# A change to a kernel

A Trainium2 kernel in raw Bass. Each change is traced through the code before it is run; then its result is given, and at the end why.

## The inputs

From the reference program:

~~~python
kernel_name = 'mk_prb_d1_jaxref_r4_2dd148'
~~~

The reference program's inputs, by name, type and shape:

~~~text
L0_attn_x: float32 [4, 1024, 256]
L0_attn_Wq: float32 [256, 256]
L0_attn_bq: float32 [256]
L0_attn_Wk: float32 [256, 256]
L0_attn_bk: float32 [256]
L0_attn_Wv: float32 [256, 256]
L0_attn_bv: float32 [256]
L0_attn_Wo: float32 [256, 256]
L0_attn_bo: float32 [256]
L0_ffn_router_w: float32 [16, 256]
L0_ffn_router_b: float32 [16]
L0_ffn_w1: float32 [1024, 256]
L0_ffn_b1: float32 [1024]
L0_ffn_w2: float32 [256, 1024]
L0_ffn_b2: float32 [256]
~~~

## The kernel

This version passes the check below. Parts that the changes do not touch are left out, as marked.

~~~python
from contextlib import ExitStack
import numpy as np
import concourse.bass as bass
from concourse import mybir
F32 = mybir.dt.float32
BF16 = mybir.dt.bfloat16
I32 = mybir.dt.int32
ALU = mybir.AluOpType
ACT = mybir.ActivationFunctionType
AX = mybir.AxisListType
P = 128
B, T, D = 4, 1024, 256
H, HD = 16, 16
F, NBLK, TOPK = 1024, 16, 4
NT = T // P
KB = D // P
FB = F // P
GH = 4
NG = H // GH
GROUPS = B * NG
HALF = 512
QTR = 256
VW = HD + 1
OW = 32
NTERM = 6
NPIECE = 3
KROWS = NTERM * HD
SROWS = KROWS + NPIECE
# ... lines 29 to 31 left out
LOWEST = -3e38
EPS = 1e-5
SCALE = 1.0 / float(HD) ** 0.5
# ... lines 35 to 40 left out
UNITS = [(c, j) for c in range(2) for j in range(NT) if j * P < (c + 1) * HALF]
NU = len(UNITS)
# ... lines 43 to 45 left out
BANKS, P_COLS, STACKS = 7, 2304, 3
MOST = 4
RUNS = ((0, 1, 2, 3), (4, 5, 6, 7), (8, 9, 10, 11))
AHEAD = NU * GH + 8
# ... lines 50 to 55 left out
def diagonal(c, j):
    return j * P >= c * HALF
def hid(b, q, *blocks):
    return [("hid", b, q, m) for m in blocks]
def ffn(b, *tiles):
    return [("ffn", b, t, part) for t in tiles for part in range(2)]
# ... lines 62 to 69 left out
COST = {"hid": 2 * 4 * QTR, "masked": 2 * 4 * QTR + QTR, "ffn": FB // 2 * 4 * D, "proj": KB * 4 * HALF, "v": KB * 4 * (D + NBLK),
        "xnT": 4 * 2 * P, "chosenT": NT * P, "out": 4 * 4 * D, "outl": 3 * 4 * D, "maxT": P, "bo": KB * 4 * D}
ON_S = ("xnT", "proj", "v", "hid")
# ... lines 73 to 79 left out
def group_work(b, g):
    more = b + 1 < B
    w = []
    if g == 0:
# ... lines 84 to 86 left out
        else:
            w += after(0, hid(b, 2, *range(FB)) + ffn(b, 4))
        if more:
            w += after(8 if b else 9, xnT_of(b + 1, 0, 1, 2, 3) + proj(b + 1, (0, 0), (0, 1)))
    elif g == 1:
        if more:
            w += after(0, proj(b + 1, (1, 0)))
        if b:
            w += after(2, ffn(b, 0))
        if more:
            w += after(3, proj(b + 1, (1, 1)))
        if b:
            w += after(4, ffn(b, 1) + hid(b, 1, *range(FB)) + ffn(b, 2))
        else:
            w += after(4, ffn(b, 5) + hid(b, 3, 0, 1, 2, 3, 4, 5))
        if more:
            w += after(9, proj(b + 1, (2, 0)))
    elif g == 2:
        if more:
            w += after(0, proj(b + 1, (2, 1)))
        if b:
            w += after(1, ffn(b, 3) + hid(b, 2, 0, 1))
# ... lines 109 to 112 left out
        if b:
            w += after(6, hid(b, 2, 2, 3, 4, 5, 6, 7) + ffn(b, 4, 5))
        else:
            w += after(7, ffn(b, 6))
    else:
        if more:
            w += after(0, values_of(b + 1, *range(NT)))
        if b:
            w += after(0, hid(b, 3, *range(FB)) + ffn(b, 6, 7))
            if not more:
                w += after(9, out_of(b, 0, 1))
        else:
            w += after(6, ffn(b, 7))
    return w
# ... lines 127 to 132 stand in the diff
        w = width(u % NU) // P
        first = min(range(len(owner) - w + 1), key=lambda i: (max(owner[i:i + w]), sum(owner[i:i + w])))
        if u >= 0:
            at.append(first * P)
            over.append(max(owner[first:first + w]))
        owner[first:first + w] = [u] * w
    return at, over
PROBS_AT, PROBS_OVER = regions()
READ = {"ffn": 810, "maxT": 500, "chosenT": 1500, "out": 1450, "outl": 800, "bo": 900,
# ... lines 142 to 148 stand in the diff
        "low": 5100, "xn": 1580, "bias": 5700}
CHAIN = ("sin", "cos", "add", "high", "rest", "mid", "low")
RELOAD = 60000
NORMALISED = {0: 1, 3: 2, 7: 3}
def arrange():
    order, bank, before = [], {}, {}
    clock, free, user, reader = 0, [0] * BANKS, [None] * BANKS, [None] * BANKS
    ready = {"scalar": 0, "vector": 0}
    maxima = [("max", n, j) for n in range(GROUPS) for j in range(NU * GH)]
    scored, maxed, summed, exps, begun = 0, 0, 0, {}, False
# ... lines 159 to 163 left out
    def pool_work(ready, *works):
        pool_todo.extend((ready, what) for what in works)
    def pump():
        nonlocal pool_free
        while pool_todo and pool_free <= clock:
            able = [todo for todo in pool_todo if todo[0] <= clock]
# ... lines 170 to 179 left out
    def engine_of(kind):
        return "scalar" if kind in ON_S or kind == "score" else "vector"
    def may_fill(kind):
        engine = engine_of(kind)
        held = sum(reader[i] == engine and free[i] > clock for i in range(BANKS))
        return min(free) <= clock and held < MOST
    def fill(what, columns):
        nonlocal clock
        at = min(range(BANKS), key=lambda i: free[i])
        clock = max(clock, free[at]) + columns
        if user[at] is not None:
            before[what] = user[at]
        bank[what], user[at], reader[at] = at, what, engine_of(what[0])
        return at
    def read(what, at, columns):
        engine = engine_of(what[0])
        ready[engine] = max(ready[engine], clock + LATE) + columns
        free[at] = ready[engine] + FREED
    def do_max():
        nonlocal maxed, wide
        what = maxima[maxed]
        i, c, w = MAXU[what[2] // GH]
        order.append(what)
        wide = w > P
        maxed += 1
        read(what, fill(what, w), 5 * w // 2 + (160 if i > 3 and c == 0 else 310))
        n, k = (maxed - 1) // (NU * GH), (maxed - 1) % (NU * GH) + 1
        if k in (4 * GH, NU * GH):
            pool_work(ready["vector"], ("split", n, 0 if k == 4 * GH else 1))
    def do_score(n, k, h):
        nonlocal scored, wide
# ... lines 211 to 218 stand in the diff
        return summed + sum(len(run) for run in RUNS if at in run)
    def do_norm():
        chore = next(chore for chore in chores if chore[2][0] == "norm")
        chores.remove(chore)
        chores.insert(0, (0, 0, chore[2]))
        do_chore()
    def do_run():
        nonlocal summed, clock
# ... lines 227 to 229 left out
        clock = max(clock, exps[stop * GH], values_free if summed % NU in (0, 4) else 0) + 500
        for u in range(summed, stop):
            order.append(("pv", u))
            clock += 4 * width(u % NU)
        summed = stop
        if stop % NU in (0, 4):
            chores.append((clock, scored + 8, ("norm", (stop - 1) // NU, 0 if stop % NU else 1)))
    def work_ready(what):
        return what[0] != "ffn" or what[1] == 0 or gated.get((what[1], what[2] // 2, 2 * what[3] + 1), clock + 1) <= clock
    def do_work(works):
        nonlocal clock, wide
        what = works.pop(0)
        while not work_ready(what):
            clock += 50
# ... lines 244 to 246 left out
        if what[0] == "ffn":
            at = fill(what[:3], COST["ffn"])
            free[at] = clock + 4000
# ... lines 250 to 252 left out
            while not work_ready(what):
                clock += 50
                pump()
            order.append(what)
            clock += COST["ffn"]
            read(what, at, READ["ffn"])
            wide = True
            return 2 * COST["ffn"]
        read(what, fill(what, cost(what)), READ[what[0]])
        if what[0] == "chosenT":
            gates[what[1]] = ready["vector"] + GATES
        elif what[0] == "hid" and what[1] and what[3] % 2:
            pool_work(max(ready["scalar"], gates.get(what[1], 0)), ("gate", what[1], what[2], what[3] // 2))
        if what[0] == "out" and what[1] + 1 < B and what[2] % 2:
            pool_work(ready["vector"] + RELOAD, ("bias", what[1] + 1, what[2] // 2))
        if what[0] == "proj" and what[3] == 1 and scored:
            chores.append((ready["scalar"] + FREED, scored + 8, ("turn",) + what[1:3]))
        elif what[0] == "v" and what[2] == NT - 1 and scored:
            chores.append((ready["scalar"] + FREED, scored + 5, ("route", what[1])))
            chores.append((ready["scalar"] + FREED, scored + 9, ("found", what[1])))
        return cost(what)
    def chore_ready():
        able = [chore for chore in chores if chore[0] <= clock]
        return able and (ready["vector"] <= clock or any(due <= scored for _, due, _ in able))
    def do_chore():
        nonlocal values_free
        able = [chore for chore in chores if chore[0] <= clock]
        late = [chore for chore in able if chore[1] <= scored]
        chore = (late or able)[0]
# ... lines 282 to 285 left out
        what = chore[2]
        order.append(what)
        ready["vector"] = max(ready["vector"], clock)
        if what[0] == "norm":
            values_free = ready["vector"] + CHORE["norm"] + FREED
        ready["vector"] += CHORE[what[0]]
        if what[0] == "turn":
            pool_work(ready["vector"], *((step,) + what[1:] for step in CHAIN))
        elif what[0] == "newton" and not any(chore[2] == what for chore in chores):
            pool_work(ready["vector"], *(("xn", what[1], t) for t in range(NT)))
    def turn_ready():
        return bool(to_turn) and split.get(to_turn[0], clock + 1) <= clock
    def do_turn():
        work = to_turn.pop(0)
        do_work([("maxT",) + work])
        placed[work] = ready["vector"] + PLACE
    def max_ready():
        return maxed < len(maxima) and maxed < scored + AHEAD and may_fill("max")
    def wide_max_ready():
        return max_ready() and MAXU[maxima[maxed][2] // GH][2] > P
    def score_ready(n, k):
        if k in (0, 4) and placed.get((n, k // 4), clock + 1) > clock:
            return False
        return may_fill("score")
# ... lines 310 to 313 left out
    pool_work(clock + 40000, *((step, 0, r) for r in (2, 3) for step in CHAIN[3:]))
    works = ffn(0, 0, 1) + hid(0, 1, *range(FB)) + ffn(0, 2, 3)
    while maxed < 16 or not score_ready(0, 0):
# ... lines 317 to 323 left out
        else:
            clock += 50
    for n in range(GROUPS):
        later = group_work(n // NG, n % NG)
        if n in NORMALISED:
            b = NORMALISED[n]
            steps = [("stats", b, t) for t in range(NT)] + [("variance", b), ("guess", b)] + [("newton", b)] * NEWTON
            chores.extend((clock, scored + 2 * j + 2, what) for j, what in enumerate(steps))
# ... lines 332 to 337 stand in the diff
                stop = run_end()
                share = total * (i + 1) / (NU * GH)
                run_ready = scored >= stop * GH
                due = n * NU + k >= stop + 1 or PROBS_OVER[n * NU + k] >= summed
                may_work = works and may_fill(works[0][0]) and work_ready(works[0])
                pump()
                if chore_ready():
                    do_chore()
                if turn_ready():
                    do_turn()
                elif run_ready and (due or exps[stop * GH] <= clock):
# ... lines 349 to 360 left out
                else:
                    clock += 50
        while works:
            do_work(works)
    for what in LAST:
        if what == "run":
            do_run()
        elif what == "norm":
            do_norm()
        else:
            do_work([what])
    pool.extend(what for _, what in pool_todo)
    return order, bank, before, pool
LAST = ["run", "norm"] + [("outl", t) for t in range(NT // 2, NT)]
ORDER, BANK, BEFORE, POOL_ORDER = arrange()
# ... lines 376 to 387 stand in the diff
        def sem(name):
            return ctx.enter_context(nc.semaphore(name))
        banks = ctx.enter_context(nc.psum_tensor("banks", [P, BANKS, HALF], F32))
        o_bank = ctx.enter_context(nc.psum_tensor("o_bank", [P, HALF], F32))
        x_sb = sb("x_sb", [P, NT, D])
        xnT = sb("xnT", [P, 2, KB, T])
        acc = sb("acc", [P, NT, D])
        wq_sb = sb("wq_sb", [P, KB, D])
# ... lines 396 to 400 left out
        bqk_sb = sb("bqk_sb", [P, 2, KB])
        bv_sb = sb("bv_sb", [P, KB])
        rb_sb = sb("rb_sb", [P, NBLK])
        bo_sb = sb("bo_sb", [P, D])
        b1_sb = sb("b1_sb", [P, FB])
        cos_sb = sb("cos_sb", [P, T])
        sin_sb = sb("sin_sb", [P, T])
        ident = sb("ident", [P, P])
# ... lines 409 to 414 stand in the diff
        k_st = sb("k_st", [P, STACKS, GH, T], BF16)
        v_sb = sb("v_sb", [P, 2, NT, H, VW])
        probs = sb("probs", [P, GH, P_COLS])
        hT = sb("hT", [P, FB, QTR])
        rope_sb = sb("rope_sb", [P, 2, 2, T])
        yT = rope_sb[:, 0]
        wo_last = x_sb[:, 0, :]
        sel = gates[0:NBLK, 1, 0:FB // 2, :].rearrange("p a (c m) -> p (a c) m", m=P)
        o_norm = sb("o_norm", [P, 2, HALF])
# ... lines 424 to 426 left out
        chosenT = sb("chosenT", [NBLK, T], BF16)
# ... lines 428 to 438 left out
        recip = sb("recip", [P, HALF // 32])
# ... lines 440 to 454 left out
        mask_in = sem("mask_in")
# ... lines 456 to 462 left out
        s_fill = sem("s_fill")
        s_out = sem("s_out")
        m_fill = sem("m_fill")
        m_out = sem("m_out")
# ... lines 467 to 478 left out
        stacked = [sem(f"stacked{i}") for i in range(STACKS)]
# ... lines 480 to 500 left out
        def _(sp):
            for u in range(NT // 2):
                t = slice(2 * u, 2 * u + 2)
                sp.dma_start(x_sb[:, t, :], x_rows[0][:, t, :]).then_inc((*x_pair_in, x_in)[u], 16)
                if u == 1:
                    sp.dma_start(ident[:], ident_c).then_inc(ident_in, 16)
# ... lines 507 to 510 left out
            sp.dma_start(cos_sb[:], cos_c).then_inc(rope_in, 16)
            sp.dma_start(sin_sb[:], sin_c).then_inc(rope_in, 16)
            sp.dma_start(wv_sb[:, :, 0:D], wvT.rearrange("(k p) n -> p k n", p=P)).then_inc(wv_in, 16)
            sp.dma_start(wv_sb[:, :, D:D + NBLK], rwT.rearrange("(k p) n -> p k n", p=P)).then_inc(wv_in, 16)
            sp.dma_start(rb_sb[:], rb.partition_broadcast(P)).then_inc(bias_in, 16)
            sp.dma_start(bo_sb[:], bo.partition_broadcast(P)).then_inc(bias_in, 16)
            sp.dma_start(b2_sb, b2.partition_broadcast(P)).then_inc(bias_in, 16)
            sp.dma_start(b1_sb[:], b1).then_inc(bias_in, 16)
            sp.dma_start(bv_sb[:], bv).then_inc(bias_in, 16)
# ... lines 520 to 525 stand in the diff
            def term_rows(b, r, t):
                return term_scratch[b % 2, r, :, :, t].rearrange("c d n -> (c d) n")
            def load_acc(b, h):
                if b:
                    sp.wait_ge(stored[h], b * 16)
                t = slice(h * NT // 2, (h + 1) * NT // 2)
                sp.dma_start(acc[:, t, :], x_rows[b][:, t, :]).then_inc(acc_in[h], 16)
            def load_x(b):
                sp.wait_ge(s_out, S_COUNT["xnT", b - 1, NT // 2 - 1])
                sp.dma_start(x_sb[:], x_rows[b]).then_inc(x_in, 16)
            def store_out(b, h):
                sp.wait_ge(m_out, M_COUNT["out", b, 2 * h + 1])
# ... lines 538 to 551 left out
            def load_first_stack():
                for qk, stack in enumerate((q_st, k_st)):
                    sp.wait_ge(first_out[qk], NTERM * 16)
                    heads = term_scratch[0, qk, 0:GH]
# ... lines 556 to 559 left out
                    for t in range(NTERM):
                        if (Q_PIECE, K_PIECE)[r % 2][t] == piece:
                            sp.dma_start(term_rows(b, r, t), pieces[:, r % 2, piece, :]).then_inc(
                                pieces_out[r // 2], 16)
            def load_stacks(n):
                if n >= GROUPS:
                    return
                b, g = n // NG, n % NG
# ... lines 568 to 574 stand in the diff
            def place_maxima(n, half):
                if n >= GROUPS:
                    return
                sp.wait_ge(m_out, M_COUNT["maxT", n, half])
                if n:
                    sp.wait_ge(max_rows[half], n * 16)
                sp.dma_start(max_scratch[half], max_pcT[:, half, :]).then_inc(max_out[half], 16)
                sp.wait_ge(max_out[half], (n + 1) * 16)
                sp.dma_start(q_st[KROWS:SROWS, n % STACKS, :, half * HALF:(half + 1) * HALF],
                             max_scratch[half].rearrange("(k c i) m -> k c (i m)", k=NPIECE, c=GH)).then_inc(
                                 max_rows[half], 16)
            def store_chosen(b):
                if b >= 3:
                    for buffer in range(2):
                        sp.wait_ge(gates_in[buffer], (b - 2) * 2 * 32)
                sp.wait_ge(m_out, M_COUNT["chosenT", b])
                sp.dma_start(gate_scratch[b % 2], chosenT[:]).then_inc(chosen_out, 16)
            def load_gates(b, q):
                if b == 1 and q == 1:
                    sp.wait_ge(s_out, S_COUNT["hid", 0, 3, FB - 1])
                elif b > 1 or q > 1:
                    sp.wait_ge(gated, (b * 4 + q - 5) * FB // 2)
                if q == 0:
                    sp.wait_ge(chosen_out, b * 16)
                tokens = slice(q * QTR, (q + 1) * QTR)
                for i in range(2):
                    rows = gate_scratch[b % 2].rearrange("(m i) t -> i m t", i=2)[i, :, tokens]
                    sp.dma_start(gates[i * 64:(i + 1) * 64, q % 2], rows.partition_broadcast(64)).then_inc(
                        gates_in[q % 2], 16)
            def store_y(n, c):
# ... lines 605 to 608 left out
                sp.dma_start(y_scratch[b % 2, n % NG, :, c * HALF:(c + 1) * HALF], o_norm[:, c, :]).then_inc(y_out[c], 16)
            def load_y(b, c, first, stop):
                sp.wait_ge(y_out[c], (b * NG + stop) * 16)
                sp.wait_ge(low_done, chain(min(b + 1, B - 1), 2))
                if b:
                    sp.wait_ge(m_fill, M_COUNT["out", b - 1, 3])
                at = first % 2 * GH * HD
                values = y_scratch[b % 2, first:stop, :, c * HALF:(c + 1) * HALF]
                values = values.rearrange("g (h v) q -> (g h) v q", h=GH)[:, 0:HD, :]
                sp.dma_start(yT[at:at + (stop - first) * GH * HD, first // 2, c * HALF:(c + 1) * HALF],
# ... lines 619 to 627 left out
            load_stacks(1)
            place_maxima(0, 0)
            store_pieces(0, 2)
            for b in range(B):
                n = b * NG
                more = b + 1 < B
                place_maxima(n, 1)
                if b == 0:
# ... lines 636 to 649 stand in the diff
                    load_acc(b, 1)
                if b + 2 < B:
                    load_x(b + 2)
                elif not more:
                    sp.wait_ge(s_out, S_COUNT["xnT", B - 1, NT // 2 - 1])
                    sp.dma_start(wo_last, wo_last_c).then_inc(wo_last_in, 16)
                place_maxima(n + 1, 1)
                if b:
                    load_gates(b, 2)
# ... lines 659 to 667 left out
                if b:
                    load_gates(b, 3)
# ... lines 670 to 690 left out
            for u in range(2, 4):
                sp.wait_ge(m_out, M_COUNT["outl", 2 * u + 1])
# ... lines 693 to 697 left out
        def _(pool):
            def rotate(step, b, r):
# ... lines 700 to 705 left out
                else:
                    pool.wait_ge(rotated, chain(b, r) * 2)
                    nc.gpsimd.tensor_tensor(y, y, y2, ALU.add).then_inc(roped, 1)
# ... lines 709 to 729 left out
            def gate(b, q, pair):
                pool.wait_ge(s_out, S_COUNT["hid", b, q, 2 * pair + 1])
# ... lines 732 to 741 left out
            def split_maxima(n, half):
                if n == 0 and half == 0:
                    pool.wait_ge(pad_set, 7)
                pool.wait_ge(m_out, M_COUNT["max", n, (NU if half else 4) * GH - 1])
                if n:
                    pool.wait_ge(m_out, M_COUNT["maxT", n - 1, half])
# ... lines 748 to 759 left out
            def add_biases(b, h):
                t = slice(h * NT // 2, (h + 1) * NT // 2)
                pool.wait_ge(acc_in[h], b * 16 + 16)
                nc.gpsimd.tensor_tensor(acc[:, t, :], acc[:, t, :], bo_sb[:, None, :].broadcast_to([P, NT // 2, D]),
                                        ALU.add).then_inc(acc_ready[h], 1)
# ... lines 765 to 772 left out
            nc.gpsimd.memset(k_st[KROWS:P, :, :, :], 1.0).then_inc(ones_set, 1)
            pool.wait_ge(ones_set, 2)
            pool.wait_ge(bias_in, 16 * 5)
            nc.gpsimd.tensor_copy(bv_wide, bv_sb[:, :, None].broadcast_to([P, KB, P])).then_inc(bv_spread, 1)
            pool.wait_ge(chosen_ready, 1)
            pool.wait_ge(m_out, M_COUNT["bo",])
            nc.gpsimd.tensor_tensor(bo_sb[:], bo_sb[:], b2_sb, ALU.add).then_inc(ones_set, 1)
# ... lines 780 to 800 left out
        def _(act):
            def filled(*what):
                act.wait_ge(s_fill, S_COUNT[what])
                return banks[:, BANK[what], :]
            def first_high_piece(r, c):
                half = slice(c * HALF, (c + 1) * HALF)
# ... lines 807 to 809 left out
            def first_mid_piece(r, c):
                half = slice(c * HALF, (c + 1) * HALF)
# ... lines 812 to 814 left out
            def take_xnT(b, u):
                t = slice(2 * u * P, 2 * (u + 1) * P)
                bank = filled("xnT", b, u)
                nc.scalar.activation(xnT[:, b % 2, :, t], bank.rearrange("p (k n) -> p k n", k=KB),
                                     ACT.Copy).then_inc(s_out, 1)
            def take_projection(b, r, c):
                mb, qk = r // 2, r % 2
                y, _ = rope_pair(r)
                bank = filled("proj", b, r, c)
# ... lines 824 to 828 left out
                nc.scalar.activation(y[:, c * HALF:(c + 1) * HALF], bank, ACT.Identity,
                                     bias=bqk_sb[:, qk, mb:mb + 1]).then_inc(s_out, 1)
            def take_v(b, t):
                bank = filled("v", b, t)
                nc.scalar.activation(v_sb[:, b % 2, t, :, 0:HD], bank[:, 0:D].rearrange("p (h d) -> p h d", h=H),
                                     ACT.Copy)
                nc.scalar.activation(raw_logits[:, t, :], bank[:, D:D + NBLK], ACT.Copy).then_inc(s_out, 1)
            def hidden(b, q, m):
                if m == 0 and (b or q):
                    act.wait_ge(m_fill, M_COUNT[("ffn", b, 2 * q - 1) if q else ("ffn", b - 1, NT - 1)])
                nc.scalar.activation(hT[:, m, :], filled("hid", b, q, m)[:, 0:QTR], ACT.Relu,
                                     bias=b1_sb[:, m:m + 1]).then_inc(s_out, 1)
            def exp(n, k, h):
                c, j = UNITS[k]
                w = (c + 1) * HALF - max(c * HALF, j * P)
# ... lines 844 to 851 stand in the diff
                elif what[0] == "proj":
                    take_projection(*what[1:])
                elif what[0] == "v":
                    take_v(*what[1:])
                elif what[0] == "hid":
                    hidden(*what[1:])
            act.wait_ge(pad_set, 1)
            nc.scalar.activation(warm[:, 1:2], warm[:, 0:1], ACT.Exp)
# ... lines 860 to 882 left out
            for what in STEPS:
                if what[0] == "score":
# ... lines 885 to 888 left out
        def _(pe):
            def free_bank(*what):
                if what in BEFORE:
                    if BEFORE[what] in S_COUNT:
                        pe.wait_ge(s_out, S_COUNT[BEFORE[what]])
                    else:
                        pe.wait_ge(m_out, M_COUNT[BEFORE[what]])
                return banks[:, BANK[what], :]
            def turn_x(b, u):
                pe.wait_ge(xn_ready, b * NT + 2 * u + 2)
                bank = free_bank("xnT", b, u)
                for k in range(KB):
                    for i in range(2):
                        at = (2 * k + i) * P
                        last = nc.tensor.transpose(bank[:, at:at + P], x_sb[:, 2 * u + i, k * P:(k + 1) * P], ident[:])
                last.then_inc(s_fill, 1)
            def project(b, r, c):
                mb, w = r // 2, (wq_sb, wk_sb)[r % 2]
                if r == 0:
                    pe.wait_ge(s_out, S_COUNT["xnT", b, 2 * c + 1])
                bank = free_bank("proj", b, r, c)
                for k in range(KB):
                    last = nc.tensor.matmul(bank, w[:, k, mb * P:(mb + 1) * P],
                                            xnT[:, b % 2, k, c * HALF:(c + 1) * HALF],
                                            start=(k == 0), stop=(k == KB - 1))
                last.then_inc(s_fill, 1)
            def values(b, t):
                bank = free_bank("v", b, t)
                for k in range(KB):
                    last = nc.tensor.matmul(bank[:, 0:D + NBLK], xnT[:, b % 2, k, t * P:(t + 1) * P], wv_sb[:, k, :],
                                            start=(k == 0), stop=(k == KB - 1))
                last.then_inc(s_fill, 1)
            def turn_chosen(b):
                pe.wait_ge(chosen_ready, b + 1)
                bank = free_bank("chosenT", b)
                for t in range(NT):
                    last = nc.tensor.transpose(bank.bitcast(BF16)[0:NBLK, t * P:(t + 1) * P], chosen[:, t, :], identb[:])
                last.then_inc(m_fill, 1)
            def hidden(b, q, m):
                bank = free_bank("hid", b, q, m)
                tokens = slice(q * QTR, (q + 1) * QTR)
                for k in range(KB):
                    last = nc.tensor.matmul(bank[:, 0:QTR], w1_sb[:, k, m * P:(m + 1) * P], xnT[:, b % 2, k, tokens],
                                            start=(k == 0), stop=(b > 0 and k == KB - 1))
                if b == 0:
                    if q == 0 and m == 0:
                        pe.wait_ge(m_out, M_COUNT["chosenT", 0])
                    last = nc.tensor.matmul(bank[:, 0:QTR], sel[:, m, :], chosenT[:, tokens], start=False, stop=True)
                last.then_inc(s_fill, 1)
            def ffn_tile(b, t, part):
                bank = free_bank("ffn", b, t) if part == 0 else banks[:, BANK["ffn", b, t], :]
                for m in range(part * FB // 2, (part + 1) * FB // 2):
                    if t % 2 == 0 and b == 0:
                        pe.wait_ge(s_out, S_COUNT["hid", b, t // 2, m])
                    elif t % 2 == 0 and m % 2 == 0:
                        pe.wait_ge(gated, (b * 4 + t // 2 - 4) * FB // 2 + m // 2 + 1)
                    last = nc.tensor.matmul(bank[:, 0:D], hT[:, m, t % 2 * P:(t % 2 + 1) * P], w2_sb[:, m, :],
                                            start=(m == 0), stop=(m == FB - 1))
                if part == 1:
                    last.then_inc(m_fill, 1)
            def max_unit(n, k, h):
                at = n % STACKS
                if k == 0 and h == 0:
                    pe.wait_ge(stacked[at], (n // STACKS + 1) * STACK_INC)
                i, c, w = MAXU[k]
                bank = free_bank("max", n, k * GH + h)
                nc.tensor.matmul(bank[:, 0:w], q_st[0:KROWS, at, h, i * P:(i + 1) * P],
                                 k_st[0:KROWS, at, h, c * HALF:c * HALF + w], start=True, stop=True).then_inc(m_fill, 1)
            def turn_maxima(n, half):
                pe.wait_ge(max_pcs, 2 * n + half + 1)
                bank = free_bank("maxT", n, half)
                nc.tensor.matmul(bank[:, 0:P], max_pc[:, half, :], identb[:], start=True, stop=True).then_inc(m_fill, 1)
            def biases():
# ... lines 962 to 964 left out
                for k in range(KB):
                    last = nc.tensor.matmul(bank[:, 0:D], bv_wide[:, k, :], wo_sb[:, k, :], start=(k == 0),
                                            stop=(k == KB - 1))
                last.then_inc(m_fill, 1)
            def out_tiles(b, u):
# ... lines 970 to 972 left out
                for i in range(2):
                    t = 2 * u + i
                    for k in range(KB):
                        last = nc.tensor.matmul(bank[:, i * D:(i + 1) * D], yT[:, k, t * P:(t + 1) * P],
                                                wo_sb[:, k, :], start=(k == 0), stop=(k == KB - 1))
                last.then_inc(m_fill, 1)
# ... lines 979 to 985 left out
            def last_out(t):
# ... lines 987 to 990 left out
                    pe.wait_ge(normed, 2 * GROUPS + i // 2)
                nc.tensor.matmul(banks[:, BANK["outl", t], 0:D], o_norm[:, 1, i * P:(i + 1) * P], wo_last, start=False,
                                 stop=True).then_inc(m_fill, 1)
            def score(n, k, h):
                c, j = UNITS[k]
                at = n % STACKS
                q0 = max(c * HALF, j * P)
                w = (c + 1) * HALF - q0
# ... lines 999 to 1015 stand in the diff
                    last = nc.tensor.matmul(o_bank[h * OW:h * OW + VW, q0:HALF], v_sb[:, b % 2, j, g * GH + h, :],
                                            probs[:, h, PROBS_AT[u]:PROBS_AT[u] + HALF - q0], start=(j == 0),
                                            stop=(j == 4 * c + 3), tile_position=(0, h * OW))
                last.then_inc(pv_done, 1)
            def work(what):
                if what[0] == "xnT":
                    turn_x(*what[1:])
                elif what[0] == "proj":
# ... lines 1024 to 1030 left out
                elif what[0] == "ffn":
# ... lines 1032 to 1037 left out
                    out_tiles(*what[1:])
            pe.wait_ge(pad_set, 2)
            for _ in range(WARM):
                nc.tensor.matmul(banks[:, BANKS - 1, :], pieces[:, 0, 0, 0:P], pieces[:, 0, 0, 0:HALF], start=True, stop=True)
            pe.wait_ge(ident_in, 16)
            for what in FIRST:
                if what == ("proj", 0, 0, 0):
                    pe.wait_ge(wqk_in, 32)
# ... lines 1046 to 1052 stand in the diff
            pe.wait_ge(ones_set, 2)
            for what in STEPS:
                if what == ("ffn", 0, 0, 0):
                    pe.wait_ge(w2_in, 16)
                if what == ("pv", 0):
                    pe.wait_ge(pad_set, 7)
                if what[0] == "score":
                    score(*what[1:])
# ... lines 1061 to 1071 left out
        def _(dve):
            ln_steps = [0]
            steps = [0]
            def filled(*what):
                dve.wait_ge(m_fill, M_COUNT[what])
                return banks[:, BANK[what], :]
# ... lines 1078 to 1093 left out
            def ln_variance(first, stop):
# ... lines 1095 to 1099 left out
                ln_link(nc.vector.tensor_scalar(var[:, first:stop], mv[:, first:stop, 1], EPS, None, ALU.add))
            def ln_guess(first, stop):
                t = slice(first, stop)
                ln_link(nc.vector.tensor_scalar(guess[:, t], var[:, t].bitcast(I32), 1, None, ALU.logical_shift_right))
                ln_link(nc.vector.tensor_scalar(rstd[:, t].bitcast(I32), guess[:, t], -1.0, RSQRT_MAGIC,
                                                ALU.mult, ALU.add))
            def ln_newton(first, stop):
# ... lines 1107 to 1109 left out
                ln_link(nc.vector.scalar_tensor_tensor(rstd[:, t], square[:, t], 1.5, rstd[:, t], ALU.add, ALU.mult))
# ... lines 1111 to 1118 left out
            def turn_halves(b, r):
# ... lines 1120 to 1122 left out
                dve.wait_ge(s_out, S_COUNT["proj", b, r, 1])
                nc.vector.stream_shuffle(y2, y, [p ^ (HD // 2) for p in range(32)]).then_inc(turned, 1)
            def first_rotation(r, c):
                half = slice(c * HALF, (c + 1) * HALF)
                y, y2 = (x[:, half] for x in rope_pair(r))
                dve.wait_ge(s_out, S_COUNT["proj", 0, r, c])
# ... lines 1129 to 1131 left out
                nc.vector.tensor_tensor(y, y, y2, ALU.add).then_inc(first_rope, 1)
            def first_remainder(r, c):
                half = slice(c * HALF, (c + 1) * HALF)
# ... lines 1135 to 1137 left out
            def first_low_piece(r, c):
                half = slice(c * HALF, (c + 1) * HALF)
# ... lines 1140 to 1143 left out
            def route_logits(b):
                dve.wait_ge(s_out, S_COUNT["v", b, NT - 1])
                link(nc.vector.tensor_tensor(logits[:, :, 0:NBLK], raw_logits[:],
                                             rb_sb[:, None, :].broadcast_to([P, NT, NBLK]), ALU.add))
                for t in range(NT):
                    last = nc.vector.max(top8[:, t, :], logits[:, t, 0:NBLK])
                link(last)
            def route_top(b):
                link(nc.vector.tensor_copy(top4[:, :, 0:TOPK], top8[:, :, 0:TOPK]))
                for t in range(NT):
                    last = nc.vector.match_replace(marked[:, t, :], top4[:, t, :], logits[:, t, :], -LOWEST)
                link(last)
                nc.vector.tensor_tensor(chosen[:], marked[:, :, 0:NBLK], logits[:, :, 0:NBLK],
                                        ALU.not_equal if b else ALU.is_equal).then_inc(chosen_ready, 1)
            def take_chosen(b):
                bank = filled("chosenT", b)
                if b == 1:
                    dve.wait_ge(s_out, S_COUNT["hid", 0, 3, FB - 1])
                elif b:
                    dve.wait_ge(chosen_out, (b - 1) * 16)
                nc.vector.tensor_copy(chosenT[:], bank.bitcast(BF16)[0:NBLK, :]).then_inc(m_out, 1)
            def max_unit(n, k, h):
                i, c, w = MAXU[k]
                half, at = i // 4, i % 4
                if c == 1:
                    dve.wait_ge(m_out, M_COUNT["max", n, (4 + at) * GH + h])
                bank = filled("max", n, k * GH + h)
                to = row_max[:, n % 2, half, h, at:at + 1]
                if half and c == 0:
                    ins = nc.vector.tensor_reduce(part_max[:, h, at:at + 1], bank[:, 0:w], AX.X, ALU.max)
                else:
                    least = part_max[:, h, at:at + 1] if half else LOWEST
# ... lines 1176 to 1181 stand in the diff
                    dve.wait_ge(max_out[half], n * 16)
                nc.vector.tensor_copy(max_pcT[:, half, :], bank[0:NPIECE * GH * 4, 0:P]).then_inc(m_out, 1)
            def add_ffn(b, t):
                bank = filled("ffn", b, t)
                dve.wait_ge(acc_ready[t // 4], b + 1)
                nc.vector.tensor_tensor(acc[:, t, :], acc[:, t, :], bank[:, 0:D], ALU.add).then_inc(m_out, 1)
            def take_biases():
                bank = filled("bo")
                nc.vector.tensor_tensor(bo_sb[:], bo_sb[:], bank[:, 0:D], ALU.add).then_inc(m_out, 1)
            def normalise(n, c):
                dve.wait_ge(pv_done, n * NU + (NU if c else 4))
# ... lines 1193 to 1197 left out
                link(nc.vector.tensor_tensor(heads[:, :, 0:HD], heads[:, :, 0:HD],
                                             recip[:, :, None].broadcast_to([P, HALF // OW, HD]), ALU.mult))
# ... lines 1200 to 1202 left out
            def normalise_last():
                n = GROUPS - 1
                dve.wait_ge(pv_done, GROUPS * NU)
# ... lines 1206 to 1209 left out
                for part in range(2):
                    q = slice(part * QTR // OW, (part + 1) * QTR // OW)
                    link(nc.vector.tensor_tensor(heads[:, q, 0:HD], heads[:, q, 0:HD],
                                                 recip[:, q, None].broadcast_to([P, QTR // OW, HD]), ALU.mult))
                    q = slice(part * QTR, (part + 1) * QTR)
                    nc.vector.transpose(o_norm[:, 1, q], o_bank[:, q]).then_inc(normed, 1)
            def add_last_out(t):
                bank = filled("outl", t)
                if t % 2 == 0:
                    dve.wait_ge(m_out, M_COUNT["ffn", B - 1, t + 1])
                nc.vector.tensor_tensor(acc[:, t, :], acc[:, t, :], bank[:, 0:D], ALU.add).then_inc(m_out, 1)
            def add_out(b, u):
                bank = filled("out", b, u)
                if u % 2 == 0:
                    dve.wait_ge(m_out, M_COUNT["ffn", b, 2 * u + 3])
                nc.vector.tensor_tensor(acc[:, 2 * u:2 * u + 2, :], acc[:, 2 * u:2 * u + 2, :],
                                        bank.rearrange("p (i n) -> p i n", i=2), ALU.add).then_inc(m_out, 1)
            def take(what):
                if what[0] == "chosenT":
                    take_chosen(*what[1:])
                elif what[0] == "ffn":
# ... lines 1231 to 1242 left out
            nc.vector.memset(pieces[:, 0, 0, 0:HALF], 1.0).then_inc(pad_set, 1)
# ... lines 1244 to 1263 left out
            first_remainder(1, 1)
            first_low_piece(1, 0)
            first_low_piece(1, 1)
            dve.wait_ge(pad_set, 7)
            dve.wait_ge(bias_in, 16 * 5)
            route_logits(0)
            route_top(0)
            take_biases()
# ... lines 1272 to 1281 stand in the diff
                    ln_variance(0, NT)
                elif what[0] == "guess":
                    ln_guess(0, NT)
                elif what[0] == "newton":
                    ln_newton(0, NT)
                elif what[0] == "turn":
                    turn_halves(*what[1:])
                elif what[0] == "route":
                    route_logits(*what[1:])
                elif what[0] == "found":
                    route_top(*what[1:])
                elif what[0] != "ffn" or what[3] == 1:
                    take(what[:3])
def constants():
    theta = np.power(np.float32(2500), (np.float32(-2.0) * np.arange(HD // 2, dtype=np.float32) / np.float32(HD)),
                     dtype=np.float32)
    angle = (np.arange(1, T + 1, dtype=np.float32)[:, None] * theta[None, :]).astype(np.float64)
    lane = np.arange(P) % (HD // 2)
    sign = np.where(np.arange(P) % HD < HD // 2, -1.0, 1.0)
    cos = np.cos(angle).T[lane].astype(np.float32)
    sin = (np.sin(angle).T[lane] * sign[:, None]).astype(np.float32)
    tri = np.zeros((P, HALF), np.float32)
    tri[:, HALF - P:] = np.where(np.arange(P)[None, :] > np.arange(P)[:, None], -BIG, 0.0)
    sel = np.zeros((NBLK, FB, P), np.float32)
    for m in range(FB):
        for i in range(P):
            sel[(m * P + i) // (F // NBLK), m, i] = -BIG
# ... lines 1309 to 1315 stand in the diff
    a = {k: np.asarray(v) for k, v in inputs.items()}
    arrays = {
        "x": a["L0_attn_x"].reshape(B * T, D),
        "wqT": a["L0_attn_Wq"].T, "bq": a["L0_attn_bq"].reshape(KB, P).T, "wkT": a["L0_attn_Wk"].T, "bk": a["L0_attn_bk"].reshape(KB, P).T,
        "wvT": a["L0_attn_Wv"].T, "bv": a["L0_attn_bv"].reshape(KB, P).T, "woT": a["L0_attn_Wo"].T, "bo": a["L0_attn_bo"],
        "rwT": a["L0_ffn_router_w"].T, "rb": a["L0_ffn_router_b"],
        "w1T": a["L0_ffn_w1"].T, "b1": a["L0_ffn_b1"].reshape(FB, P).T, "w2T": a["L0_ffn_w2"].T, "b2": a["L0_ffn_b2"],
    }
    arrays.update(constants())
    wo_last = np.zeros((GH, OW, D), np.float32)
    wo_last[:, :HD] = arrays["woT"][(H - GH) * HD:].reshape(GH, HD, D)
    arrays["wo_last"] = wo_last.reshape(P, D)
    arrays = {f"in_{k}": np.ascontiguousarray(v) for k, v in arrays.items()}
# ... lines 1329 to 1331 left out
    pieces = nc.dram_tensor("term_scratch", [2, 4, P // HD, HD, NTERM, T], BF16, kind="Internal").ap()
    values = nc.dram_tensor("y_scratch", [2, NG, P, T], F32, kind="Internal").ap()
    scratch = nc.dram_tensor("max_scratch", [2, NPIECE * GH * 4, P], BF16, kind="Internal").ap()
    chosen = nc.dram_tensor("gate_scratch", [2, NBLK, T], BF16, kind="Internal").ap()
    out = nc.dram_tensor("out", [B * T, D], F32, kind="ExternalOutput").ap()
    block_kernel(nc, *args, pieces, scratch, values, chosen, out)
    r = _run(nc, [arrays], core_ids=[0])
    return r.results[0]["out"].reshape(B, T, D)
~~~

## The check

Each version is built for the chip and then run in the instruction-level simulator with its race detector on. The run must end, and the outputs must be finite and agree with the reference within bounds. A version can fail by a data race, a semaphore race, a deadlock, NaN or inf, wrong values, a read of memory that it has not written, or a refusal by the build. The simulator fills memory that was never written with NaN and refuses most reads of bytes that still belong to an earlier tile. The race detector takes semaphore waits and drains, with what follows from them, as order. Queue order serves between TensorE's matmuls and transposes, except in the row-tile case below; on another engine it does not order a compute instruction's write after an earlier compute instruction's read, whatever the distance. It also counts as data races, when nothing orders them, two engines on one PSUM bank and 32-partition quadrant, reads included; two matmuls from different row tiles of one tiling mode into one bank and quadrant; and two Pool instructions in which different Q7 cores both read or both write the same 16 partitions, the cores being counted from each operand's start partition. A wait on an engine's compute instruction covers its earlier compute instructions. Most reads of SBUF or PSUM bytes last written under another tensor's name are refused, padding included.

## Change 1, to the kernel above

~~~diff
--- before.py
+++ after.py
@@ -127,6 +127,10 @@
 def width(k):
     c, j = UNITS[k]
     return (c + 1) * HALF - max(c * HALF, j * P)
+def shared(k):
+    return HALF // width(k)
+def masked_late(n, k):
+    return diagonal(*UNITS[k]) and (width(k) <= QTR)
 def regions():
     owner, at, over = [-4 * NU] * (P_COLS // P), [], []
     for u in range(-3 * NU, GROUPS * NU):
@@ -142,7 +146,7 @@
         "hid": 830, "xnT": 1140, "proj": 1380, "v": 830}
 CHORE = {"norm": 4900, "turn": 2900, "route": 3000, "found": 6000, "stats": 800, "variance": 1800, "guess": 1000,
          "newton": 1450}
-LATE, FREED = 460, 370
+LATE, FREED, HANDED = 460, 370, 420
 SPLIT, PLACE = 1200, 16000
 GATED, GATES = 500, 20000
 POOL = {"gate": 2700, "split": 3600, "sin": 5640, "cos": 5640, "add": 5640, "high": 2500, "rest": 5100, "mid": 2500,
@@ -211,8 +215,13 @@
         what = ("score", n, k, h)
         order.append(what)
         wide = not diagonal(*UNITS[k])
-        scored += 1
-        read(what, fill(what, width(k) + (P if diagonal(*UNITS[k]) else 0)), 11 * width(k) // 5 + 30)
+        scored += shared(k)
+        columns, late = shared(k) * width(k), masked_late(n, k)
+        at = fill(what, columns + (shared(k) * P if diagonal(*UNITS[k]) and not late else 0))
+        if late:
+            ready["vector"] = max(ready["vector"], clock + LATE) + 5 * shared(k) * P // 2 + 180
+            ready["scalar"] = max(ready["scalar"], ready["vector"] + HANDED - LATE)
+        read(what, at, 11 * columns // 5 + 30)
         exps[scored] = free[bank[what]]
     def run_end():
         at = summed % NU
@@ -332,6 +341,8 @@
         total, done = sum(cost(what) for what in works + [what for _, what in later]), 0
         for i in range(NU * GH):
             k, h = i // GH, i % GH
+            if h % shared(k):
+                continue
             while later and later[0][0] <= k:
                 works.append(later.pop(0)[1])
             while True:
@@ -376,12 +387,13 @@
 SPLITS = {what[1:]: i for i, what in enumerate(what for what in POOL_ORDER if what[0] == "split")}
 STEPS = ORDER[len(FIRST):]
 S_ORDER = [what for what in ORDER if what[0] in ON_S + ("score",)]
-M_ORDER = [what[:3] for what in ORDER if what[0] in READ and what[0] not in ON_S and (what[0] != "ffn" or what[3] == 1)
-           or what[0] == "max"]
+M_ORDER = [what if what[0] == "score" else what[:3] for what in ORDER
+           if what[0] in READ and what[0] not in ON_S and (what[0] != "ffn" or what[3] == 1) or what[0] == "max"
+           or what[0] == "score" and masked_late(*what[1:3])]
 S_COUNT = {what: n + 1 for n, what in enumerate(S_ORDER)}
 M_COUNT = {what: n + 1 for n, what in enumerate(M_ORDER)}
 def block_kernel(nc, x, wqT, bq, wkT, bk, wvT, bv, woT, bo, rwT, rb, w1T, b1, w2T, b2,
-                 cos_c, sin_c, ident_c, identb_c, tri_c, sel_c, wo_last_c, term_scratch, max_scratch, y_scratch, gate_scratch, out):
+                 cos_c, sin_c, ident_c, identb_c, tri_c, late_tri_c, sel_c, wo_last_c, term_scratch, max_scratch, y_scratch, gate_scratch, out):
     with ExitStack() as ctx:
         def sb(name, shape, dt=F32):
             return ctx.enter_context(nc.sbuf_tensor(name, shape, dt))
@@ -409,6 +421,7 @@
         identb = sb("identb", [P, P], BF16)
         tri = sb("tri", [P, HALF], BF16)
         tri_k = tri[:, HALF - P:HALF]
+        late_tri = sb("late_tri", [P, P], BF16)
         gates = sb("gates", [P, 2, FB, QTR], BF16)
         pieces = sb("pieces", [P, 2, NPIECE, T], BF16)
         q_st = sb("q_st", [P, STACKS, GH, T], BF16)
@@ -520,6 +533,7 @@
             sp.dma_start(identb[:], identb_c).then_inc(mask_in, 16)
             sp.dma_start(tri[:], tri_c).then_inc(mask_in, 16)
             sp.dma_start(sel, sel_c).then_inc(mask_in, 16)
+            sp.dma_start(late_tri[:], late_tri_c).then_inc(mask_in, 16)
             sp.dma_start(w1_sb[:], w1T.rearrange("(k p) n -> p k n", p=P)).then_inc(w1_in, 16)
             sp.dma_start(w2_sb[:], w2T.rearrange("(k p) n -> p k n", p=P)).then_inc(w2_in, 16)
             sp.dma_start(wo_sb[:], woT.rearrange("(k p) n -> p k n", p=P)).then_inc(wo_in, 16)
@@ -568,7 +582,7 @@
                 mb, at = g // 2, n % STACKS
                 sp.wait_ge(pieces_out[mb], (b + 1) * PIECES_INC)
                 if n >= STACKS:
-                    sp.wait_ge(s_out, S_COUNT["score", n - STACKS, NU - 1, GH - 1])
+                    sp.wait_ge(s_out, S_COUNT["score", n - STACKS, NU - 1, GH - shared(NU - 1)])
                 for qk, stack in enumerate((q_st, k_st)):
                     heads = term_scratch[b % 2, 2 * mb + qk, (g % 2) * GH:(g % 2 + 1) * GH]
                     sp.dma_start(stack[0:KROWS, at], heads.rearrange("c d t n -> (d t) c n")).then_inc(stacked[at], 16)
@@ -636,14 +650,14 @@
                     store_pieces(0, 3)
                 load_stacks(n + 2)
                 if b:
+                    store_chosen(b)
                     store_y(n - 1, 1)
                     load_y(b - 1, 1, 2, 4)
+                    load_gates(b, 0)
+                    load_gates(b, 1)
                 store_y(n, 0)
                 place_maxima(n + 1, 0)
                 if b:
-                    store_chosen(b)
-                    load_gates(b, 0)
-                    load_gates(b, 1)
                     store_out(b - 1, 0)
                     load_acc(b, 0)
                     store_out(b - 1, 1)
@@ -844,8 +858,11 @@
                 u = n * NU + k
                 if h == 0 and PROBS_OVER[u] >= 0:
                     act.wait_ge(pv_done, PROBS_OVER[u] + 1)
-                nc.scalar.activation(probs[:, h, PROBS_AT[u]:PROBS_AT[u] + w], filled("score", n, k, h)[:, 0:w],
-                                     ACT.Exp, scale=SCALE).then_inc(s_out, 1)
+                if masked_late(n, k):
+                    act.wait_ge(m_out, M_COUNT["score", n, k, h])
+                bank = filled("score", n, k, h)[:, 0:shared(k) * w].rearrange("p (h w) -> p h w", w=w)
+                nc.scalar.activation(probs[:, h:h + shared(k), PROBS_AT[u]:PROBS_AT[u] + w], bank, ACT.Exp,
+                                     scale=SCALE).then_inc(s_out, 1)
             def take(what):
                 if what[0] == "xnT":
                     take_xnT(*what[1:])
@@ -999,17 +1016,22 @@
                 if j == 0 and h == 0:
                     pe.wait_ge(max_rows[c], (n + 1) * 16)
                 bank = free_bank("score", n, k, h)
-                last = nc.tensor.matmul(bank[:, 0:w], k_st[0:SROWS, at, h, j * P:(j + 1) * P],
-                                        q_st[0:SROWS, at, h, q0:q0 + w], start=True, stop=not diagonal(c, j))
-                if diagonal(c, j):
-                    last = nc.tensor.matmul(bank[:, 0:P], tri_k, identb[:], start=False, stop=True)
+                bank = bank[:, 0:shared(k) * w].rearrange("p (h w) -> p h w", w=w)
+                mask = diagonal(c, j) and not masked_late(n, k)
+                for i in range(shared(k)):
+                    last = nc.tensor.matmul(bank[:, i], k_st[0:SROWS, at, h + i, j * P:(j + 1) * P],
+                                            q_st[0:SROWS, at, h + i, q0:q0 + w], start=(i == 0),
+                                            stop=i == shared(k) - 1 and not mask)
+                if mask:
+                    last = nc.tensor.matmul(bank[:, :, 0:P], tri_k, identb[:, None, :].broadcast_to([P, shared(k), P]),
+                                            start=False, stop=True)
                 last.then_inc(s_fill, 1)
             def pv(u):
                 n, k = u // NU, u % NU
                 b, g = n // NG, n % NG
                 c, j = UNITS[k]
                 q0 = max(c * HALF, j * P) - c * HALF
-                pe.wait_ge(s_out, S_COUNT["score", n, k, GH - 1])
+                pe.wait_ge(s_out, S_COUNT["score", n, k, GH - shared(k)])
                 if j == 0 and (n or c):
                     pe.wait_ge(normed, 2 * n + c)
                 for h in range(GH):
@@ -1046,7 +1068,7 @@
                 if what == ("v", 0, 0):
                     pe.wait_ge(wv_in, 32)
                 if what == ("chosenT", 0):
-                    pe.wait_ge(mask_in, 48)
+                    pe.wait_ge(mask_in, 64)
                 if what == ("hid", 0, 0, 0):
                     pe.wait_ge(w1_in, 16)
                 work(what)
@@ -1176,6 +1198,12 @@
                     ins = nc.vector.tensor_tensor_reduce(bank[:, 0:w], bank[:, 0:w], tri[:, HALF - w:HALF],
                                                          1.0, least, ALU.add, ALU.max, to)
                 ins.then_inc(m_out, 1)
+            def mask(n, k, h):
+                w = width(k)
+                dve.wait_ge(s_fill, S_COUNT["score", n, k, h])
+                bank = banks[:, BANK["score", n, k, h], 0:shared(k) * w].rearrange("p (h w) -> p h w", w=w)[:, :, 0:P]
+                nc.vector.tensor_tensor(bank, bank, late_tri[:, None, :].broadcast_to([P, shared(k), P]),
+                                        ALU.add).then_inc(m_out, 1)
             def copy_maxima(n, half):
                 bank = filled("maxT", n, half)
                 if n:
@@ -1272,10 +1300,13 @@
             take_chosen(0)
             turn_halves(0, 2)
             turn_halves(0, 3)
-            dve.wait_ge(mask_in, 48)
+            dve.wait_ge(mask_in, 64)
             for what in STEPS:
                 if what[0] == "max":
                     max_unit(what[1], what[2] // GH, what[2] % GH)
+                elif what[0] == "score":
+                    if masked_late(*what[1:3]):
+                        mask(*what[1:])
                 elif what[0] == "stats":
                     ln_stats(*what[1:])
                 elif what[0] == "variance":
@@ -1309,7 +1340,7 @@
     eye = np.eye(P, dtype=np.float32)
     bf = mybir.dt.np(BF16)
     return {"cos": cos, "sin": sin, "ident": eye, "identb": eye.astype(bf), "tri": tri.astype(bf),
-            "sel": sel.astype(bf)}
+            "late_tri": np.ascontiguousarray(tri[:, HALF - P:].T).astype(bf), "sel": sel.astype(bf)}
 def kernel(**inputs):
     import concourse.bacc as _bacc
     from concourse.bass_utils import run_bass_kernel_spmd as _run
~~~

### Trace

1. Hunks in order.
- `shared`, `masked_late`: new helpers over the 12 units.
- `HANDED = 420`: a timing constant.
- `do_score`: counts `scored += shared(k)` and adjusts the modelled clocks.
- Group loop: `if h % shared(k): continue`, so fewer score entries are emitted.
- `M_ORDER`: late-masked scores are added, which shifts `M_COUNT`. `block_kernel` gains `late_tri_c`.
- `late_tri`: a new SBUF tensor, [128, 128] BF16, with one more load on `mask_in`.
- `load_stacks`: the `S_COUNT` key becomes `GH - shared(NU - 1)`.
- SP order: `store_chosen` and `load_gates(b, 0/1)` move earlier.
- `exp`: waits on `m_out` for late units and reads several heads from one bank.
- `score`: several matmuls into one bank; the mask matmul only when not late.
- `pv`: the key becomes `GH - shared(k)`.
- `mask_in` thresholds go from 48 to 64 on PE and DVE.
- DVE `mask`: waits `s_fill`, adds in PSUM, increments `m_out`; dispatched from `STEPS`.
- `constants`: supplies `late_tri`.

2. Unit shapes. `UNITS` has c=0 with j=0..3 and c=1 with j=0..7, so NU=12. Widths for k=0..3 are 512, 384, 256, 128; for k=4..8 they are 512; for k=9, 10, 11 they are 384, 256, 128. `shared` is therefore 1, 1, 2, 4 for k=0..3, 1 for k=4..9, then 2 and 4. `masked_late` holds for k=2, 3, 10, 11. Entries emitted: h=0 and h=2 for k=2 and 10; h=0 only for k=3 and 11. A group thus has six late scores, and 16 groups have 96.

3. Do the renamed keys exist? `GH - shared(NU - 1)` is 4-4=0, and ("score", n, 11, 0) is emitted. `pv` uses h=3 for unshared units, h=2 for k=2 and 10, h=0 for k=3 and 11; each is the last entry of its unit. `scored` still gains 4 per unit, so a value like `stop * GH` is still reached and `exps` is set at it. This closes.

4. Does sharing a bank break accumulation? For k=3 the four outputs are 128 columns each, 512 in all, one 2 KiB bank. Only i=0 has `start=True`, so the bits of the bank are cleared once; the later heads find clear bits in disjoint columns and overwrite. The Trainium skill gives this idiom for groups with disjoint columns in one bank and quadrant. For k=2, 2×256=512 likewise fits. The PE mask remains for k=0, 1, 8, 9, where `shared` is 1: `bank[:, :, 0:P]` is [128, 1, 128], matching the broadcast of `identb`.

5. Is the DVE mask legal, and is its bank protected? `tensor_tensor(bank, bank, late_tri..., ALU.add)` has one PSUM input and one SBUF input, and an FP32 output in PSUM. `late_tri` is loaded under `mask_in`, now four loads of 16, and DVE waits 64 before `STEPS`. The bank is filled before `s_fill` reaches the count that DVE waits for. ACT waits both `act.wait_ge(m_out, M_COUNT["score", n, k, h])` and `filled`. The next user of the bank waits for `s_out`, since `free_bank` tests `S_COUNT` first and the score is in it. ACT's completion implies the DVE mask, so PE, DVE and ACT are ordered on that bank.

6. The mask's orientation. The old term is `tri_k` against an identity, which puts `tri_k.T` into the bank. `late_tri` is `tri[:, HALF - P:].T`, added directly. The values agree.

7. Is `M_COUNT` used for anything beside `m_out`? Yes. DVE's `filled` does `dve.wait_ge(m_fill, M_COUNT[what])`. One list thus numbers two semaphores: fills by PE on `m_fill`, and takings by DVE on `m_out`. The new list adds a place for each late score. On the `m_out` side `mask` ends in `.then_inc(m_out, 1)`, so that count matches. On the `m_fill` side the whole of `score` is visible to its end: the sole increment is `last.then_inc(s_fill, 1)`. `mask` does not touch `m_fill` either.

8. By hand around the first late score, ("score", 0, 2, 0). Let m entries of `M_ORDER` precede it. Its `M_COUNT` is m+1. DVE masks it after `s_fill`, and `m_out` becomes m+1. Take the next entry X to be a `max`: its `M_COUNT` is m+2. PE's fill of X raises `m_fill` from m to m+1. DVE waits for m+2 and cannot take X when it is full; it needs a further fill from PE. After ("score", 0, 2, 2) and ("score", 0, 3, 0) the shortfall is three, and after group 0 it is six.

9. Can PE run ahead enough to hide the shortfall? PE must fill entries that DVE has not taken, and each sits in one of `BANKS = 7` banks. `free_bank` makes PE wait for `m_out` or `s_out` of the bank's former user. DVE executes `STEPS` in order, so while it is stuck at X, later masks do not run either; ACT's `exp` of those scores waits on `m_out`, and PE's `pv` waits on ACT. A middle trip: by the end of group 1 the shortfall is twelve, more than the seven banks can hold beyond X (an `ffn` tile or pair takes a bank as well). PE then waits for DVE and DVE waits for PE.

10. The last trip does not depend on the interleaving. The final `outl` entry has `M_COUNT` equal to the length of `M_ORDER`, while PE's increments total that length less 96. `filled("outl", 7)` could never be satisfied, even with unlimited banks. Could a left-out line supply the 96? The left-out lines are unchanged by the diff. In the passing version PE's `m_fill` count had to match a list without scores, so nothing there adds one per late score.

11. Could the late waits also let a fault happen sooner? They are too strict: `m_fill` lags its threshold, so no consumer reads early. SP's `sp.wait_ge(m_fill, M_COUNT["out", b - 1, 3])` is likewise only late.

12. The moved SP block. `store_chosen(b)` and the two `load_gates` now precede `store_y(n, 0)`. Their own waits travel with them: `gates_in` in `store_chosen` for `b >= 3`, `chosenT`, `chosen_out`, `gated`, or the last `hid` of batch 0 for buffer 1, where `sel` lives. Whether the earlier wait on `chosenT` delays `store_y(n - 1, 1)` into a cycle depends on left-out scheduling lines; it does not alter the finding, since group 0 already starves.

13. Weighing. Bank sharing, the DVE operand, the new load and the keys hold. The fault that is certain on every schedule is the missing `m_fill` increment for late scores, against a `M_COUNT` that counts them. DVE is expected to stall in the early groups, with PE blocked on its banks and ACT on masks. No race or wrong value is seen before it. The forecast is a hang.

Verdict before the run: it deadlocks (chance of passing: 3 in 100).

### Result

The version deadlocked.

~~~text
DeadlockException: Deadlock detected!
simulate(): machine quiescent with 13 timeline(s) still parked — deadlock:
  Core 0: DVE waits for PE, PE waits for DVE.
  Core 0: DVE is stuck at I-9361 (CustomDveAnt, kernel.py:1198): m_fill (Sem125) is 105 and must be >= 106. PE I-4015 (Matmult, kernel.py:972) would add 1, but PE is stuck at it; 749 more instructions would add to it.
  Core 0: PE is stuck at I-4015 (Matmult, kernel.py:972): m_out (Sem126) is 105 and must be >= 106. DVE I-11900 (ISA, kernel.py:1198) would add 1, but comes 1 instruction after I-9361, where DVE is stuck; 845 more instructions would add to it.
  Core 0: PL is stuck at I-762 (EventSemaphore, just before kernel.py:764): m_out (Sem126) is 105 and must be >= 110. DVE I-11900 (ISA, kernel.py:1198) would add 1, but comes 1 instruction after I-9361, where DVE is stuck; 845 more instructions would add to it.
  Core 0: SP is stuck at I-155 (DMACopy, kernel.py:549): s_out (Sem124) is 83 and must be >= 85. ACT I-1598 (Activation, kernel.py:864) would add 1, but comes 1 instruction after I-159
~~~

## Trying a fix

Trace steps 7 to 9 found it: DVE, at the maximum on line 1198, has m_fill 105 but needs 106, while PE at line 972 needs m_out 106. A repair must supply one PE increment of m_fill per late score, which left-out waits using M_COUNT also get.

~~~diff
--- before.py
+++ after.py
@@ -1023,4 +1023,6 @@
                                             q_st[0:SROWS, at, h + i, q0:q0 + w], start=(i == 0),
                                             stop=i == shared(k) - 1 and not mask)
+                    if i == 0 and masked_late(n, k):
+                        last.then_inc(m_fill, 1)
                 if mask:
                     last = nc.tensor.matmul(bank[:, :, 0:P], tri_k, identb[:, None, :].broadcast_to([P, shared(k), P]),
~~~

Every late score has at least two matmuls, so the first can raise m_fill and the last s_fill. The 96 missing increments come from PE in M_ORDER's order, and DVE's mask still waits on s_fill for the whole bank, so no reader starts early. The remaining risk is a fault the stall hid, such as the SP block moved before store_y closing a cycle. Its waits look satisfiable, so a pass is likely. Chance of passing: 85 in 100.

The patched version passed the check.

The pass confirms that the missing increments were the fault. The patch cures it and gives up no part of the change; the patched version was not run on a chip. "A repair must supply one PE increment" is too strong: fill thresholds numbered without scores, used in DVE's `filled`, ACT's `hidden`, `load_y` and any left-out wait on `m_fill`, would serve too. That left-out waits use `M_COUNT` was a guess. The moved SP block was not tested alone.

## Why change 1 failed

The rule comes from the code: a count that a wait uses must be matched by increments on that same semaphore. Before the change `M_ORDER` held only entries that PE fills on `m_fill` and DVE takes on `m_out`, so one numbering served both.

A chip would be harmed too (not run): the last threshold exceeds all the increments there are, and the Trainium skill's page on debugging hangs names unsatisfiable semaphore waits as a cause.

The trace in hindsight. The forecast was right. Step 7 decided it. Step 10 made it certain on any schedule, and its shortfall of 96 agrees with the totals in the message: `m_fill` can reach 105 + 1 + 749 = 855, `m_out` 105 + 1 + 845 = 951. Step 9's kind of cycle is the one reported. Its twelve by the end of group 1 was an illustration; the stop came at `m_out` 105.

Step 12 left a doubt resting on left-out scheduling lines. The patch leaves the built order as it was, so the pass of the patched version settles that doubt in the simulator. The late mask of steps 5 and 6 and the bank sharing of step 4 run in the patched version as well, and their results agree with the reference within bounds.

To carry over. When a change adds entries to a list whose positions serve as wait thresholds, find every semaphore compared with those positions, and check that each one gets an increment for each new entry, or that its thresholds are numbered without the new entries.
